# A change to a kernel

A Trainium2 kernel in Tile for eight cores. Each change is traced through the code before it is run; then its result is given, and at the end why.

## The kernel

This version passes the check below. Lines that stand in the diff are not repeated here, as marked.

~~~python
import numpy as np
from concourse import bass, mybir
BF = mybir.dt.bfloat16
F32 = mybir.dt.float32
AF = mybir.ActivationFunctionType
ALU = mybir.AluOpType
NT = 8
G = 2
TPG = NT // G
GT = TPG * 128
SHIFT = 28.0
def input_shard_spec():
    return {
        "x": (("core_a", "core_b", "hbm"), None, None),
        "ctx_2048": (("core_a", "core_b", "hbm"), None, None),
    }
def kernel(tc, ins, outs):
    nc = tc.nc
    out = outs[0]
    W = {k.replace("L1_xattn_", ""): v for k, v in ins.items()}
    pools = [
        tc.tile_pool(name="const", bufs=1),
# ... lines 23 to 30 stand in the diff
    const, work, ptp, small, vp, qk, t2k, psum = [p.__enter__() for p in pools]
    load = {"act": 0.0, "dve": 0.0}
    def ps_f32():
        return psum.tile([128, 2, 512], F32, tag="ps", name="ps")
    def ps_bf():
        return psum.tile([128, 2, 1024], BF, tag="ps", name="ps")
    def ca(n):
        load["act"] += n * 0.833 + 60
    def cd(n, r=1.0):
        load["dve"] += n * 1.042 / r + 68
    def evac(o, i, n, bf=False):
        a = load["act"] + n * 0.833 + 60
        d = load["dve"] + n * 1.042 / (2 if bf else 1) + 68
        if a <= d:
            nc.scalar.copy(o, i)
            load["act"] = a
        else:
            nc.vector.tensor_copy(out=o, in_=i)
            load["dve"] = d
    ident_d = nc.inline_tensor(np.eye(128, dtype=np.float32), name="ident_c")
    mk = np.zeros((128, 4), np.float32)
    for p in range(128):
        mk[p, (p % 32) // 8] = 1.0
    mask_d = nc.inline_tensor(mk, name="mask_c")
    ident = const.tile([128, 128], BF, name="ident")
# ... lines 56 to 110 stand in the diff
    wv1 = load_w160("a1_wv", 1280)
    wo1 = load_wo("a1_wo")
    wk2 = load_w256("a2_wk", 1280)
    wv2 = load_w256("a2_wv", 1280)
    wq2 = load_w160("a2_wq", 1280)
    wo2 = load_wo("a2_wo")
    wf1 = load_w160("ff_w1", 1280)
# ... lines 118 to 134 stand in the diff
        width = raw.shape[2]
        ps = ps_bf()
        for k in range(nk):
            kw = min(128, width - 128 * k)
            nc.tensor.transpose(ps[0:kw, 0, k * 256 : k * 256 + 128], raw[:, 0, 128 * k : 128 * k + kw], ident[:])
            nc.tensor.transpose(ps[0:kw, 0, k * 256 + 128 : k * 256 + 256], raw[:, 1, 128 * k : 128 * k + kw], ident[:])
        for k in range(nk):
            kw = min(128, width - 128 * k)
            if kw < 128:
                nc.vector.memset(t[:, k, :].bitcast(F32), 0.0)
            nc.vector.tensor_copy(out=t[0:kw, k, 0:160], in_=ps[0:kw, 0, k * 256 : k * 256 + 160])
            nc.vector.tensor_copy(
                out=t[0:kw, k, 160:256].rearrange("p (r c) -> p r c", r=3),
# ... lines 148 to 171 stand in the diff
        for i in range(TPG):
            xt = xres[:, g * TPG + i, :]
            nc.vector.tensor_scalar(out=nh[:, i, 0:160], in0=xt, scalar1=mv[:, i, 0:1], scalar2=rstd[:, i : i + 1],
                                    op0=ALU.subtract, op1=ALU.mult)
            nc.gpsimd.tensor_copy(out=nh[:, i, 160:256].rearrange("p (r c) -> p r c", r=3),
                                  in_=nh[:, i, 128:160].unsqueeze(1).broadcast_to([128, 3, 32]))
            cd(250)
        ps = ps_bf()
        for k in range(2):
            for i in range(TPG):
                nc.tensor.transpose(ps[:, k, i * 128 : i * 128 + 128], nh[:, i, 128 * k : 128 * k + 128], ident[:])
        nT = work.tile([128, 2, GT], BF, name="nT", bufs=3)
        c = 2 * (li - 1)
        nc.vector.tensor_scalar(out=nT[:, 0, :], in0=ps[:, 0, 0:GT], scalar1=vcol[:, c : c + 1], scalar2=vcol[:, c + 1 : c + 2],
                                op0=ALU.mult, op1=ALU.add)
# ... lines 187 to 418 stand in the diff
        for g in range(G):
            cc.remote_dma_broadcast_einops(ev[g][:], y[g][:].rearrange("p a b -> p (a b)"), remote_sem=cc.sems[g], repeat="R p f -> S p R f")
        for g in range(G):
            cc.wait_inc(cc.sems[g], 16, acquire=[ev[g][:]])
    for g in range(G):
        for r in range(8):
            nc.sync.dma_start(out=of[:, r, g * TPG : g * TPG + TPG], in_=ev[g][:, r].rearrange("t (p c) -> t p c", c=160))
    for p in reversed(pools):
        p.__exit__(None, None, None)
~~~

## The check

Each version is built for the chip and then run in the instruction-level simulator with its race detector on. The run must end, and the outputs must be finite and agree with the reference within bounds. A version can fail by a data race, a semaphore race, a deadlock, NaN or inf, wrong values, a read of memory that it has not written, or a refusal by the build. The simulator fills memory that was never written with NaN and refuses most reads of bytes that still belong to an earlier tile. Tile gives a tile its slot at its first write; tiles of one tag take their slots in the order in which the code first writes them, while other ready work may be reordered; a deadlock over slots is found when the kernel is built. The race detector takes semaphore waits and drains, with what follows from them, as order. Queue order serves between TensorE's matmuls and transposes, except in the row-tile case below; on another engine it does not order a compute instruction's write after an earlier compute instruction's read, whatever the distance. It also counts as data races, when nothing orders them, two engines on one PSUM bank and 32-partition quadrant, reads included; two matmuls from different row tiles of one tiling mode into one bank and quadrant; and two Pool instructions in which different Q7 cores both read or both write the same 16 partitions, the cores being counted from each operand's start partition. A wait on an engine's compute instruction covers its earlier compute instructions. Most reads of SBUF or PSUM bytes last written under another tensor's name are refused, padding included.

## Change 1, to the kernel above

~~~diff
--- before.py
+++ after.py
@@ -23,8 +23,8 @@
         tc.tile_pool(name="work", bufs=2),
         tc.tile_pool(name="pt", bufs=4),
         tc.tile_pool(name="small", bufs=4),
-        tc.tile_pool(name="vp", bufs=11),
-        tc.tile_pool(name="qk", bufs=5),
+        tc.tile_pool(name="vp", bufs=3),
+        tc.tile_pool(name="qk", bufs=4),
         tc.tile_pool(name="t2k", bufs=6),
         tc.tile_pool(name="psum", bufs=4, space=bass.MemoryType.PSUM),
     ]
@@ -56,55 +56,54 @@
     nc.gpsimd.dma_start(ident[:], ident_d[:])
     mask = const.tile([128, 4], F32, name="mask")
     nc.gpsimd.dma_start(mask[:], mask_d[:])
-    xin = const.tile([128, NT, 160], BF, name="xin")
-    cin = const.tile([128, NT, 256], BF, name="cin")
     xf = W["x"][:].rearrange("b s c -> (b s) c").rearrange("(p t) c -> t p c", t=128)
     cf = W["ctx_2048"][:].rearrange("b s c -> (b s) c").rearrange("(p t) c -> t p c", t=128)
     w0 = {}
+    cin = [const.tile([128, TPG, 256], BF, name=f"cin{g}") for g in range(G)]
+    xin = [const.tile([128, TPG, 160], BF, name=f"xin{g}") for g in range(G)]
     for nm, kk in (("Wk", 256), ("Wq", 160), ("Wv", 256), ("Wo", 160)):
         w0[nm] = const.tile([128, 2, kk], BF, name="raw" + nm)
-        nc.vector.memset(w0[nm][:].bitcast(F32), 0.0)
-    nc.sync.dma_start(out=cin[:, 0:4], in_=cf[:, 0:4])
+        nc.vector.memset(w0[nm][:, 1, :].bitcast(F32), 0.0)
+    nc.sync.dma_start(out=cin[0][:], in_=cf[:, 0:TPG])
     for nm in ("Wk", "Wq", "Wv", "Wo"):
         src = W["L0_xattn_" + nm]
         nc.scalar.dma_start(out=w0[nm][:, 0, :], in_=src[0:128, :])
         nc.scalar.dma_start(out=w0[nm][0:32, 1, :], in_=src[128:160, :])
-    nc.sync.dma_start(out=xin[:, 0:4], in_=xf[:, 0:4])
-    nc.sync.dma_start(out=cin[:, 4:8], in_=cf[:, 4:8])
-    nc.sync.dma_start(out=xin[:, 4:8], in_=xf[:, 4:8])
+        if nm == "Wk":
+            nc.sync.dma_start(out=xin[0][:], in_=xf[:, 0:TPG])
+    nc.sync.dma_start(out=cin[1][:], in_=cf[:, TPG:NT])
+    nc.sync.dma_start(out=xin[1][:], in_=xf[:, TPG:NT])
     vec = const.tile([16, 256], BF, name="vec")
     nc.vector.memset(vec[:].bitcast(F32), 0.0)
-    for i, nm in enumerate(("ln1_g", "ln1_b", "ln2_g", "ln2_b", "ln3_g", "ln3_b")):
-        nc.gpsimd.dma_start(vec[i : i + 1, 0:160], W[nm][:].unsqueeze(0))
-        nc.gpsimd.dma_start(
-            vec[i : i + 1, 160:256].rearrange("o (r c) -> o r c", r=3),
-            W[nm][128:160].unsqueeze(0).unsqueeze(0).broadcast_to([1, 3, 32]),
-        )
-    nc.gpsimd.dma_start(vec[6:16, 0:128], W["ff_b1"][:].rearrange("(r c) -> r c", r=10))
     def bcast_row(nm):
         t = const.tile([128, 160], BF, name="bc_" + nm)
         nc.gpsimd.dma_start(t[:], W[nm][:].unsqueeze(0).broadcast_to([128, 160]))
         return t
     b_o0 = bcast_row("L0_xattn_bo")
+    for i, nm in enumerate(("ln1_g", "ln1_b", "ln2_g", "ln2_b", "ln3_g", "ln3_b")):
+        nc.sync.dma_start(vec[i : i + 1, 0:160], W[nm][:].unsqueeze(0))
+        nc.sync.dma_start(
+            vec[i : i + 1, 160:256].rearrange("o (r c) -> o r c", r=3),
+            W[nm][128:160].unsqueeze(0).unsqueeze(0).broadcast_to([1, 3, 32]),
+        )
+    nc.sync.dma_start(vec[6:16, 0:128], W["ff_b1"][:].rearrange("(r c) -> r c", r=10))
     b_a1 = bcast_row("a1_bo")
     b_a2 = bcast_row("a2_bo")
     b_f2 = bcast_row("ff_b2")
     def load_w160(nm, n):
-        t = const.tile([128, 2, n], BF, name="w_" + nm)
-        nc.vector.memset(t[:, 1, :].bitcast(F32), 0.0)
-        nc.sync.dma_start(out=t[:, 0, :], in_=W[nm][0:128, :])
-        nc.sync.dma_start(out=t[0:32, 1, :], in_=W[nm][128:160, :])
-        return t
+        t = const.tile([128, n], BF, name="w_" + nm)
+        u = const.tile([128, n], BF, name="wt_" + nm)
+        nc.sync.dma_start(out=t[:], in_=W[nm][0:128, :])
+        for r in range(4):
+            nc.sync.dma_start(out=u[32 * r : 32 * r + 32, :], in_=W[nm][128:160, :])
+        return t, u
     def load_w256(nm, n):
         t = const.tile([128, 2, n], BF, name="w_" + nm)
         nc.sync.dma_start(out=t[:], in_=W[nm][:].rearrange("(k p) n -> p k n", p=128))
         return t
     def load_wo(nm):
-        t = const.tile([128, 5, 2, 160], BF, name="w_" + nm)
-        v = W[nm][:].rearrange("(t j h d) c -> j d t h c", t=5, j=2, h=2)
-        for j in range(2):
-            for h in range(2):
-                nc.sync.dma_start(out=t[64 * j : 64 * j + 64, :, h, :], in_=v[j][:, :, h, :])
+        t = const.tile([128, 10, 160], BF, name="w_" + nm)
+        nc.sync.dma_start(out=t[:], in_=W[nm][:].rearrange("(k p) n -> p k n", p=128))
         return t
     wq1 = load_w160("a1_wq", 1280)
     wk1 = load_w160("a1_wk", 1280)
@@ -118,17 +117,19 @@
     wf2 = const.tile([128, 5, 160], BF, name="wf2")
     nc.sync.dma_start(out=wf2[:], in_=W["ff_w2"][:].rearrange("(k p) n -> p k n", p=128))
     v0blk = const.tile([128, NT * 2, 10, 18], BF, name="v0blk")
-    nc.gpsimd.memset(v0blk[:], 0.0)
+    nc.gpsimd.memset(v0blk[:].bitcast(F32), 0.0)
     nc.gpsimd.memset(v0blk[0:64, :, :, 8:9], 1.0)
     nc.gpsimd.memset(v0blk[64:128, :, :, 17:18], 1.0)
-    v1t = {}
-    v2t = {}
-    K2 = {}
-    pv = ps_bf()
-    nc.tensor.transpose(pv[:, 0, 0:16], vec[:, 0:128], ident[0:16, 0:16])
-    nc.tensor.transpose(pv[:, 0, 16:32], vec[:, 128:256], ident[0:16, 0:16])
+    NPT = 6
+    ptb = [const.tile([128, 8, 128], BF, name=f"ptb{i}") for i in range(NPT)]
+    for t in ptb:
+        nc.gpsimd.memset(t[:].bitcast(F32), 0.0)
+    ptn = [0]
+    epsc = const.tile([128, 1], F32, name="epsc")
+    nc.vector.memset(epsc[:], 1e-5)
+    shc = const.tile([128, 1], F32, name="shc")
+    nc.vector.memset(shc[:], -SHIFT)
     vcol = const.tile([128, 32], F32, name="vcol")
-    nc.vector.tensor_copy(out=vcol[:], in_=pv[:, 0, 0:32])
     def wT(nm, nk):
         t = const.tile([128, nk, 256], BF, name="T" + nm)
         raw = w0[nm]
@@ -148,24 +149,21 @@
                 in_=ps[0:kw, 0, k * 256 + 128 : k * 256 + 160].unsqueeze(1).broadcast_to([kw, 3, 32]),
             )
         return t
-    kT0 = wT("Wk", 2)
-    qT0 = wT("Wq", 2)
-    vT0 = wT("Wv", 2)
-    oT0 = wT("Wo", 2)
     xres = const.tile([128, NT, 160], F32, name="xres")
     y = [const.tile([128, TPG, 160], BF, name=f"y{g}") for g in range(G)]
-    ctxT = const.tile([128, 2, NT * 128], BF, name="ctxT")
-    def layer_norm(g, li):
+    ctxT = [const.tile([128, 2, GT], BF, name=f"ctxT{g}") for g in range(G)]
+    T0 = {}
+    st = [dict() for _ in range(G)]
+    def layer_norm(g, li, bias):
         mv = small.tile([128, TPG, 2], F32, name="mv")
         for i in range(TPG):
-            st = small.tile([128, 6], F32, name="st")
-            nc.vector.bn_stats(out=st[:], in_=xres[:, g * TPG + i, :])
-            nc.vector.bn_aggr(out=mv[:, i, :], in_=st[:])
+            sx = small.tile([128, 6], F32, name="st")
+            nc.vector.bn_stats(out=sx[:], in_=xres[:, g * TPG + i, :])
+            nc.vector.bn_aggr(out=mv[:, i, :], in_=sx[:])
             cd(160)
             cd(10)
         lnv = small.tile([128, TPG], F32, name="lnv")
-        eps = epsc[:]
-        nc.scalar.activation(lnv[:], mv[:, :, 1], AF.Ln, bias=eps)
+        nc.scalar.activation(lnv[:], mv[:, :, 1], AF.Ln, bias=epsc[:])
         rstd = small.tile([128, TPG], F32, name="rstd")
         nc.scalar.activation(rstd[:], lnv[:], AF.Exp, scale=-0.5)
         nh = t2k.tile([128, TPG, 256], BF, name="nh", tag="t2k")
@@ -187,232 +185,347 @@
         nc.scalar.activation(nT[:, 1, :], ps[:, 1, 0:GT], AF.Identity, scale=vcol[:, 16 + c : 17 + c], bias=vcol[:, 17 + c : 18 + c])
         cd(512, 2)
         ca(720)
-        return nT
-    epsc = const.tile([128, 1], F32, name="epsc")
-    nc.vector.memset(epsc[:], 1e-5)
-    shc = const.tile([128, 1], F32, name="shc")
-    nc.vector.memset(shc[:], -SHIFT)
-    def proj_T(dst, w, srcs, off=0):
-        for c in range(0, 10, 2):
-            ps = ps_f32()
-            for cc in range(2):
-                for k in range(2):
-                    nc.tensor.matmul(ps[:, cc, 0:GT], w[:, k, (c + cc) * 128 : (c + cc) * 128 + 128], srcs(k),
-                                     start=(k == 0), stop=(k == 1))
-            evac(dst[:, c : c + 2, off : off + GT], ps[:, :, 0:GT], 2 * GT)
-    def proj_V(vt, w, srcs, g):
-        for i in range(TPG):
-            vt[g * TPG + i] = vp.tile([128, 20, 65], BF, name="vt", tag="vt")
-            nc.gpsimd.memset(vt[g * TPG + i][:, :, 64:65], 1.0)
-            for lo, hi in ((0, 16), (16, 20)):
-                ps = ps_f32()
-                for bk in range((hi - lo + 7) // 8):
-                    h0 = lo + 8 * bk
-                    h1 = min(hi, h0 + 8)
-                    for k in range(2):
-                        nc.tensor.matmul(ps[:, bk, 0 : (h1 - h0) * 64], srcs(k, i), w[:, k, h0 * 64 : h1 * 64],
-                                         start=(k == 0), stop=(k == 1))
-                n = hi - lo
-                if n == 16:
-                    evac(vt[g * TPG + i][:, lo:hi, 0:64], ps[:].rearrange("p b (h d) -> p (b h) d", d=64), 1024)
-                else:
-                    evac(vt[g * TPG + i][:, lo:hi, 0:64], ps[:, 0, 0:256].rearrange("p (h d) -> p h d", d=64), 256)
-    def attn_tile(QT, KT, koff, vt, i, wo, bias, p):
-        ot = work.tile([128, 2, 10, 64], BF, name="On")
-        for jh in range(2):
-            ps = ps_f32()
-            for j5 in range(5):
-                j = jh * 5 + j5
-                for bp in range(2):
-                    t0 = i * 128 + bp * 64
-                    for hp in range(2):
-                        r = slice(64 * hp, 64 * hp + 64)
-                        nc.tensor.matmul(ps[64 * bp : 64 * bp + 64, hp, j5 * 64 : j5 * 64 + 64],
-                                         KT[r, j, koff + t0 : koff + t0 + 64], QT[r, j, t0 : t0 + 64], start=True, stop=True)
-            pt = ptp.tile([128, 2, 320], BF, name="pt")
-            nc.scalar.activation(pt[:], ps[:, :, 0:320], AF.Exp, bias=shc[:], scale=0.125)
-            ca(750)
-            po = ps_f32()
-            for j5 in range(5):
-                j = jh * 5 + j5
-                for hp in range(2):
-                    for bp in range(2):
-                        r = slice(64 * bp, 64 * bp + 64)
-                        nc.tensor.matmul(po[64 * hp : 64 * hp + 64, bp, j5 * 65 : j5 * 65 + 65],
-                                         pt[r, hp, j5 * 64 : j5 * 64 + 64], vt[r, 2 * j + hp, :], start=True, stop=True)
-            pov = po[:, :, 0:325].rearrange("p b (j d) -> p b j d", d=65)
-            rz = small.tile([128, 2, 5], F32, name="rz")
-            nc.vector.reciprocal(out=rz[:], in_=pov[:, :, :, 64])
-            for bp in range(2):
-                nc.vector.tensor_tensor(out=ot[:, bp, jh * 5 : jh * 5 + 5, :], in0=pov[:, bp, :, 0:64],
-                                        in1=rz[:, bp, :].unsqueeze(2).broadcast_to([128, 5, 64]), op=ALU.mult)
-                cd(320)
-            cd(60)
-        pst = ps_bf()
-        for b in range(2):
-            for t in range(5):
-                nc.tensor.transpose(pst[:, b, t * 128 : t * 128 + 128],
-                                    ot[:, b, 2 * t : 2 * t + 2, :].rearrange("p j d -> p (j d)"), ident[:])
-        OT = work.tile([128, 10, 2, 64], BF, name="OT")
-        for b in range(2):
-            evac(OT[:, :, b, :], pst[:, b, 0:640].rearrange("p (t q) -> p t q", q=64), 640, True)
-        pw = ps_f32()
-        for th in range(10):
-            nc.tensor.matmul(pw[:, 0, 0:160], OT[:, th, :, :].rearrange("p b q -> p (b q)"), wo[:, th // 2, th % 2, :],
-                             start=(th == 0), stop=(th == 9))
-        nc.vector.tensor_tensor(out=xres[:, p, :], in0=pw[:, 0, 0:160], in1=xres[:, p, :], op=ALU.add)
-        cd(160)
-    def add_bias(g, b):
         for i in range(TPG):
             p = g * TPG + i
-            nc.gpsimd.tensor_tensor(out=xres[:, p, :], in0=xres[:, p, :], in1=b[:], op=ALU.add)
-    def layer0(g):
-        xr = t2k.tile([128, TPG, 256], BF, name="xr", tag="t2k")
+            nc.gpsimd.tensor_tensor(out=xres[:, p, :], in0=xres[:, p, :], in1=bias[:], op=ALU.add)
+        st[g]["nT"] = nT
+    def unit160(items, srcs):
+        n = len(items)
+        tiles = [ps_f32() for _ in range((n + 1) // 2)]
+        banks = [tiles[b // 2][:, b % 2, :] for b in range(n)]
+        for b, (lhs, rhs, lt, rt, w) in enumerate(items):
+            nc.tensor.matmul(banks[b][:, 0:w], lhs, rhs, start=True, stop=False)
+        for b, (lhs, rhs, lt, rt, w) in enumerate(items):
+            nc.tensor.matmul(banks[b][:, 0:w], lt, rt, start=False, stop=True)
+        return tiles
+    def projT_unit(g, chunks):
+        nT = st[g]["nT"]
+        items = []
+        for b, (dst, dc, (w, wt), c) in enumerate(chunks):
+            r = slice(32 * b, 32 * b + 32)
+            cs = slice(c * 128, c * 128 + 128)
+            items.append((w[:, cs], nT[:, 0, :], wt[r, cs], nT[r, 1, :], GT))
+        tiles = unit160(items, None)
+        for t, ps in enumerate(tiles):
+            prs = chunks[2 * t : 2 * t + 2]
+            (d0, c0, _, _) = prs[0]
+            if len(prs) == 2 and prs[1][0] is d0 and prs[1][1] == c0 + 1:
+                evac(d0[:, c0 : c0 + 2, :], ps[:], 1024)
+            else:
+                for k, (d, c, _, _) in enumerate(prs):
+                    evac(d[:, c, :], ps[:, k, :], 512)
+    def projV_unit(g, V, wv, h0, h1):
+        nT = st[g]["nT"]
+        w, wt = wv
+        items = []
+        cs = slice(h0 * 64, h1 * 64)
+        for i in range(TPG):
+            r = slice(32 * i, 32 * i + 32)
+            ts = slice(128 * i, 128 * i + 128)
+            items.append((nT[:, 0, ts], w[:, cs], nT[r, 1, ts], wt[r, cs], (h1 - h0) * 64))
+        tiles = unit160(items, None)
+        for t, ps in enumerate(tiles):
+            for k in range(2):
+                if h1 - h0 == 8:
+                    break
+            n = (h1 - h0) * 64
+            evac_v(V, 2 * t, h0, h1, ps)
+    def evac_v(V, i0, h0, h1, ps):
+        n = (h1 - h0) * 64
+        evac(V[:, i0 : i0 + 2, h0:h1, 0:64], ps[:, :, 0:n].rearrange("p b (h d) -> p b h d", d=64), 2 * n)
+    def new_v():
+        V = vp.tile([128, TPG, 20, 65], BF, name="V", tag="V")
+        nc.gpsimd.memset(V[:, :, :, 64:65], 1.0)
+        return V
+    def new_qk():
+        return qk.tile([128, 10, GT], BF, name="QK", tag="qk")
+    def seg_qkv1(g):
+        d = st[g]
+        def first():
+            d["Q"], d["K"], d["V"] = new_qk(), new_qk(), new_v()
+        chunks = [("Q", c) for c in range(10)] + [("K", c) for c in range(10)]
+        segs = []
+        for u in range(5):
+            def f(u=u):
+                if u == 0:
+                    first()
+                projT_unit(g, [(d[n], c, wq1 if n == "Q" else wk1, c) for n, c in chunks[4 * u : 4 * u + 4]])
+            segs.append(f)
+        for h0, h1 in ((0, 8), (8, 16), (16, 20)):
+            segs.append(lambda h0=h0, h1=h1: projV_unit(g, d["V"], wv1, h0, h1))
+        return segs
+    def seg_q2(g):
+        d = st[g]
+        segs = []
+        for cs in (range(0, 4), range(4, 8), range(8, 10)):
+            def f(cs=cs):
+                if cs[0] == 0:
+                    d["Q"] = new_qk()
+                projT_unit(g, [(d["Q"], c, wq2, c) for c in cs])
+            segs.append(f)
+        return segs
+    def seg_kv2(g):
+        d = st[g]
+        segs = []
+        for c in range(0, 10, 2):
+            def f(c=c):
+                if c == 0:
+                    d["K2"], d["V2"] = new_qk(), new_v()
+                ps = ps_f32()
+                for cc in range(2):
+                    for k in range(2):
+                        nc.tensor.matmul(ps[:, cc, :], wk2[:, k, (c + cc) * 128 : (c + cc) * 128 + 128], ctxT[g][:, k, :],
+                                         start=(k == 0), stop=(k == 1))
+                evac(d["K2"][:, c : c + 2, :], ps[:], 1024)
+            segs.append(f)
+        for h0, h1 in ((0, 8), (8, 16), (16, 20)):
+            for i0 in (0, 2):
+                def f(h0=h0, h1=h1, i0=i0):
+                    ps = ps_f32()
+                    n = (h1 - h0) * 64
+                    for b in range(2):
+                        i = i0 + b
+                        for k in range(2):
+                            nc.tensor.matmul(ps[:, b, 0:n], ctxT[g][:, k, 128 * i : 128 * i + 128], wv2[:, k, h0 * 64 : h1 * 64],
+                                             start=(k == 0), stop=(k == 1))
+                    evac_v(d["V2"], i0, h0, h1, ps)
+                segs.append(f)
+        return segs
+    def seg_attn(g, Kn, Vn, wo):
+        d = st[g]
+        pj = [(i, j) for i in range(TPG) for j in range(10)]
+        loc = {}
+        def S(u):
+            ps = ps_f32()
+            pt = ptb[ptn[0] % NPT]
+            ptn[0] += 1
+            for s, (i, j) in enumerate(pj[4 * u : 4 * u + 4]):
+                for hp in range(2):
+                    r = slice(64 * hp, 64 * hp + 64)
+                    nc.tensor.matmul(ps[:, hp, 128 * s : 128 * s + 128], d[Kn][r, j, 128 * i : 128 * i + 128],
+                                     d["Q"][r, j, 128 * i : 128 * i + 128], start=True, stop=True)
+                    loc[(i, 2 * j + hp)] = (pt, 4 * hp + s)
+            v = ps[:].rearrange("p b (s q) -> p (b s) q", q=128)
+            for bp in range(2):
+                r = slice(64 * bp, 64 * bp + 64)
+                nc.scalar.activation(pt[r, :, r], v[r, :, r], AF.Exp, bias=shc[r, :], scale=0.125)
+                ca(512)
+        def PV(i):
+            on = work.tile([128, 20, 64], BF, name="On")
+            d[("on", i)] = on
+            for hh in range(2):
+                po = ps_f32()
+                for k in range(10):
+                    h = 10 * hh + k
+                    pt, sl = loc[(i, h)]
+                    nc.tensor.matmul(po[:, k // 5, (k % 5) * 65 : (k % 5) * 65 + 65], pt[:, sl, :], d[Vn][:, i, h, :], start=True, stop=True)
+                pov = po[:, :, 0:325].rearrange("p b (j d) -> p b j d", d=65)
+                rz = small.tile([128, 2, 5], F32, name="rz")
+                nc.vector.reciprocal(out=rz[:], in_=pov[:, :, :, 64])
+                nc.vector.tensor_tensor(out=on[:, 10 * hh : 10 * hh + 10, :].rearrange("p (b j) d -> p b j d", b=2), in0=pov[:, :, :, 0:64],
+                                        in1=rz[:].unsqueeze(3).broadcast_to([128, 2, 5, 64]), op=ALU.mult)
+                cd(640)
+                cd(60)
+        def T(i):
+            on = d[("on", i)]
+            ps = ps_bf()
+            for j in range(10):
+                nc.tensor.transpose(ps[:, j // 5, (j % 5) * 128 : (j % 5) * 128 + 128], on[:, 2 * j : 2 * j + 2, :].rearrange("p j d -> p (j d)"), ident[:])
+            OT = work.tile([128, 10, 128], BF, name="OT")
+            evac(OT[:].rearrange("p (b j) q -> p b j q", b=2), ps[:, :, 0:640].rearrange("p b (j q) -> p b j q", q=128), 1280, True)
+            d[("OT", i)] = OT
+        def WO(i):
+            p = g * TPG + i
+            pw = ps_f32()
+            for j in range(10):
+                nc.tensor.matmul(pw[:, 0, 0:160], d[("OT", i)][:, j, :], wo[:, j, :], start=(j == 0), stop=(j == 9))
+            nc.vector.tensor_tensor(out=xres[:, p, :], in0=pw[:, 0, 0:160], in1=xres[:, p, :], op=ALU.add)
+            cd(160)
+        return [
+            lambda: S(0), lambda: S(1), lambda: S(2), lambda: PV(0),
+            lambda: S(3), lambda: S(4), lambda: (T(0), PV(1)),
+            lambda: S(5), lambda: (S(6), WO(0)), lambda: (S(7), T(1)), lambda: PV(2),
+            lambda: (S(8), WO(1)), lambda: (S(9), T(2)), lambda: PV(3),
+            lambda: WO(2), lambda: (T(3)), lambda: WO(3),
+        ]
+    def seg_l0(g):
+        d = st[g]
         p0 = g * TPG
-        nc.gpsimd.tensor_copy(out=xr[:, :, 0:160], in_=xin[:, p0 : p0 + TPG, :])
-        for r in range(3):
-            nc.gpsimd.tensor_copy(out=xr[:, :, 160 + 32 * r : 192 + 32 * r], in_=xin[:, p0 : p0 + TPG, 128:160])
-        for i in range(TPG):
-            nc.gpsimd.tensor_tensor(out=xres[:, p0 + i, :], in0=xin[:, p0 + i, :], in1=b_o0[:], op=ALU.add)
-        ps = ps_bf()
-        for k in range(2):
+        def a0():
+            xr = t2k.tile([128, TPG, 256], BF, name="xr", tag="t2k")
+            nc.gpsimd.tensor_copy(out=xr[:, :, 0:160], in_=xin[g][:])
+            for r in range(3):
+                nc.gpsimd.tensor_copy(out=xr[:, :, 160 + 32 * r : 192 + 32 * r], in_=xin[g][:, :, 128:160])
             for i in range(TPG):
-                nc.tensor.transpose(ps[:, k, i * 128 : i * 128 + 128], cin[:, p0 + i, 128 * k : 128 * k + 128], ident[:])
-        evac(ctxT[:, :, g * GT : g * GT + GT], ps[:, :, 0:GT], 1024, True)
-        ps = ps_bf()
-        for k in range(2):
-            for i in range(TPG):
-                nc.tensor.transpose(ps[:, k, i * 128 : i * 128 + 128], xr[:, i, 128 * k : 128 * k + 128], ident[:])
-        xT = t2k.tile([128, 2, GT], BF, name="xT", tag="t2k")
-        evac(xT[:], ps[:, :, 0:GT], 1024, True)
-        k0 = t2k.tile([128, 2, GT], BF, name="k0", tag="t2k")
-        q0 = t2k.tile([128, 2, GT], BF, name="q0", tag="t2k")
-        for dst, w, src, off in ((k0, kT0, ctxT, g * GT), (q0, qT0, xT, 0)):
+                nc.gpsimd.tensor_tensor(out=xres[:, p0 + i, :], in0=xin[g][:, i, :], in1=b_o0[:], op=ALU.add)
+            ps = ps_bf()
+            for k in range(2):
+                for i in range(TPG):
+                    nc.tensor.transpose(ps[:, k, i * 128 : i * 128 + 128], cin[g][:, i, 128 * k : 128 * k + 128], ident[:])
+            evac(ctxT[g][:], ps[:, :, 0:GT], 1024, True)
+            ps = ps_bf()
+            for k in range(2):
+                for i in range(TPG):
+                    nc.tensor.transpose(ps[:, k, i * 128 : i * 128 + 128], xr[:, i, 128 * k : 128 * k + 128], ident[:])
+            xT = t2k.tile([128, 2, GT], BF, name="xT", tag="t2k")
+            evac(xT[:], ps[:, :, 0:GT], 1024, True)
+            d["xT"] = xT
+        def kq(which):
+            w, src = (T0["Wk"], ctxT[g]) if which == "k0" else (T0["Wq"], d["xT"])
+            dst = t2k.tile([128, 2, GT], BF, name=which, tag="t2k")
             ps = ps_f32()
             for c in range(2):
                 for k in range(2):
-                    nc.tensor.matmul(ps[:, c, 0:GT], w[:, k, c * 128 : c * 128 + 128], src[:, k, off : off + GT],
-                                     start=(k == 0), stop=(k == 1))
+                    nc.tensor.matmul(ps[:, c, 0:GT], w[:, k, c * 128 : c * 128 + 128], src[:, k, :], start=(k == 0), stop=(k == 1))
             evac(dst[:], ps[:, :, 0:GT], 1024)
-        km = work.tile([128, 2, 2 * TPG, 4, 64], BF, name="km", tag="km", bufs=2)
-        for c in range(2):
-            for v in range(4):
-                nc.vector.tensor_scalar(out=km[:, c, :, v, :], in0=k0[:, c, :].rearrange("p (b k) -> p b k", k=64), scalar1=mask[:, v : v + 1], scalar2=None, op0=ALU.mult)
-                cd(200)
-        ps = ps_f32()
-        for b in range(2 * TPG):
+            d[which] = dst
+            if which == "k0":
+                km = work.tile([128, 2, 2 * TPG, 4, 64], BF, name="km", tag="km", bufs=2)
+                for c in range(2):
+                    for v in range(4):
+                        nc.vector.tensor_scalar(out=km[:, c, :, v, :], in0=dst[:, c, :].rearrange("p (b k) -> p b k", k=64),
+                                                scalar1=mask[:, v : v + 1], scalar2=None, op0=ALU.mult)
+                        cd(200)
+                d["km"] = km
+        def v0():
+            ps = ps_f32()
+            for b in range(2 * TPG):
+                for hp in range(2):
+                    for k in range(2):
+                        nc.tensor.matmul(ps[64 * hp : 64 * hp + 64, b // 4, (b % 4) * 80 : (b % 4) * 80 + 80],
+                                         ctxT[g][:, k, b * 64 : b * 64 + 64],
+                                         T0["Wv"][:, k, 0:160].rearrange("p (j h d) -> p h j d", h=2, d=8)[:, hp],
+                                         start=(k == 0), stop=(k == 1))
             for hp in range(2):
+                for bb in range(2):
+                    evac(v0blk[64 * hp : 64 * hp + 64, g * 2 * TPG + 4 * bb : g * 2 * TPG + 4 * bb + 4, :, 9 * hp : 9 * hp + 8].rearrange("p b j d -> p (b j) d"),
+                         ps[64 * hp : 64 * hp + 64, bb, 0:320].rearrange("p (bj d) -> p bj d", d=8), 320)
+        def s0(i, half):
+            km, q0 = d["km"], d["q0"]
+            pts = d.setdefault(("pts", i), {})
+            ps = ps_f32()
+            pt = ptp.tile([128, 2, 320], BF, name="pt")
+            for bk in range(2):
+                rg = 2 * half + bk
+                r = slice(32 * rg, 32 * rg + 32)
+                slots = [(bp, 2 * rg + v) for bp in range(2) for v in range(2)] + [(half, 8 + bk)]
+                for s, (bp, jj) in enumerate(slots):
+                    t0 = i * 128 + bp * 64
+                    c = 0 if jj < 8 else 1
+                    v = jj % 2
+                    nc.tensor.matmul(ps[:, bk, s * 64 : s * 64 + 64], km[r, c, 2 * i + bp, 2 * v : 2 * v + 2, :].rearrange("p v k -> p (v k)"),
+                                     q0[r, c, t0 : t0 + 64], start=True, stop=True)
+                    pts[(bp, jj)] = pt[:, bk, s * 64 : s * 64 + 64]
+            nc.scalar.activation(pt[:], ps[:, :, 0:320], AF.Exp, scale=float(1.0 / np.sqrt(8.0)))
+            ca(640)
+        def pv0(i0):
+            po = ps_f32()
+            for i in (i0, i0 + 1):
+                for (bp, jj), sl in sorted(d[("pts", i)].items(), key=lambda z: (z[0][1], z[0][0])):
+                    nc.tensor.matmul(po[64 * bp : 64 * bp + 64, i % 2, jj * 18 : jj * 18 + 18],
+                                     sl, v0blk[:, 2 * (p0 + i) + bp, jj, :], start=True, stop=True)
+            pov = po[:, :, 0:180].rearrange("p b (h d) -> p b h d", d=9)
+            rz = small.tile([128, 2, 20], F32, name="rz0")
+            nc.vector.reciprocal(out=rz[:], in_=pov[:, :, :, 8])
+            cd(240)
+            if i0 == 0:
+                d["on0"] = t2k.tile([128, TPG, 256], BF, name="on0", tag="t2k")
+                nc.gpsimd.memset(d["on0"][:, :, 160:256], 0.0)
+            nc.vector.tensor_tensor(out=d["on0"][:, i0 : i0 + 2, 0:160].rearrange("p b (h d) -> p b h d", d=8), in0=pov[:, :, :, 0:8],
+                                    in1=rz[:].unsqueeze(3).broadcast_to([128, 2, 20, 8]), op=ALU.mult)
+            cd(320)
+        def t0():
+            on = d["on0"]
+            ps = ps_bf()
+            for k in range(2):
+                for i in range(TPG):
+                    nc.tensor.transpose(ps[:, k, i * 128 : i * 128 + 128], on[:, i, 128 * k : 128 * k + 128], ident[:])
+            oT = t2k.tile([128, 2, GT], BF, name="oT", tag="t2k")
+            evac(oT[:], ps[:, :, 0:GT], 1024, True)
+            d["oT"] = oT
+        def wo0():
+            pw = ps_f32()
+            for i in range(TPG):
                 for k in range(2):
-                    nc.tensor.matmul(ps[64 * hp : 64 * hp + 64, b // 4, (b % 4) * 80 : (b % 4) * 80 + 80],
-                                     ctxT[:, k, g * GT + b * 64 : g * GT + b * 64 + 64],
-                                     vT0[:, k, 0:160].rearrange("p (j h d) -> p h j d", h=2, d=8)[:, hp],
-                                     start=(k == 0), stop=(k == 1))
-        for hp in range(2):
-            for bb in range(2):
-                evac(v0blk[64 * hp : 64 * hp + 64, g * 2 * TPG + 4 * bb : g * 2 * TPG + 4 * bb + 4, :, 9 * hp : 9 * hp + 8].rearrange("p b j d -> p (b j) d"),
-                     ps[64 * hp : 64 * hp + 64, bb, 0:320].rearrange("p (bj d) -> p bj d", d=8), 320)
-        po = ps_f32()
+                    nc.tensor.matmul(pw[:, i // 2, (i % 2) * 160 : (i % 2) * 160 + 160], d["oT"][:, k, i * 128 : i * 128 + 128],
+                                     T0["Wo"][:, k, 0:160], start=(k == 0), stop=(k == 1))
+            nc.vector.tensor_tensor(out=xres[:, p0 : p0 + 4, :].rearrange("p (b i) c -> p b i c", b=2),
+                                    in0=pw[:, :, 0:320].rearrange("p b (i c) -> p b i c", c=160),
+                                    in1=xres[:, p0 : p0 + 4, :].rearrange("p (b i) c -> p b i c", b=2), op=ALU.add)
+            cd(640)
+        segs = [a0, lambda: kq("k0"), lambda: kq("q0"), v0]
         for i in range(TPG):
-            pts = {}
             for half in range(2):
-                ps = ps_f32()
-                pt = ptp.tile([128, 2, 320], BF, name="pt")
-                for bk in range(2):
-                    rg = 2 * half + bk
-                    r = slice(32 * rg, 32 * rg + 32)
-                    slots = [(bp, 2 * rg + v) for bp in range(2) for v in range(2)] + [(half, 8 + bk)]
-                    for s, (bp, jj) in enumerate(slots):
-                        t0 = i * 128 + bp * 64
-                        c = 0 if jj < 8 else 1
-                        v = jj % 2
-                        nc.tensor.matmul(ps[:, bk, s * 64 : s * 64 + 64], km[r, c, 2 * i + bp, 2 * v : 2 * v + 2, :].rearrange("p v k -> p (v k)"),
-                                         q0[r, c, t0 : t0 + 64], start=True, stop=True)
-                        pts[(bp, jj)] = pt[:, bk, s * 64 : s * 64 + 64]
-                nc.scalar.activation(pt[:], ps[:, :, 0:320], AF.Exp, scale=float(1.0 / np.sqrt(8.0)))
-                ca(640)
-            for (bp, jj), sl in sorted(pts.items(), key=lambda z: (z[0][1], z[0][0])):
-                nc.tensor.matmul(po[64 * bp : 64 * bp + 64, i // 2, (i % 2) * 180 + jj * 18 : (i % 2) * 180 + jj * 18 + 18],
-                                 sl, v0blk[:, 2 * (p0 + i) + bp, jj, :], start=True, stop=True)
-        pov = po[:, :, 0:360].rearrange("p b (h d) -> p b h d", d=9)
-        rz = small.tile([128, 2, 40], F32, name="rz0")
-        nc.vector.reciprocal(out=rz[:], in_=pov[:, :, :, 8])
-        cd(480)
-        on = t2k.tile([128, TPG, 256], BF, name="on0", tag="t2k")
-        nc.gpsimd.memset(on[:, :, 160:256], 0.0)
-        for b in range(2):
-            for ii in range(2):
-                nc.vector.tensor_tensor(out=on[:, 2 * b + ii, 0:160].rearrange("p (h d) -> p h d", d=8),
-                                        in0=pov[:, b, 20 * ii : 20 * ii + 20, 0:8],
-                                        in1=rz[:, b, 20 * ii : 20 * ii + 20].unsqueeze(2).broadcast_to([128, 20, 8]), op=ALU.mult)
-                cd(160)
-        ps = ps_bf()
-        for k in range(2):
-            for i in range(TPG):
-                nc.tensor.transpose(ps[:, k, i * 128 : i * 128 + 128], on[:, i, 128 * k : 128 * k + 128], ident[:])
-        oT = t2k.tile([128, 2, GT], BF, name="oT", tag="t2k")
-        evac(oT[:], ps[:, :, 0:GT], 1024, True)
-        pw = ps_f32()
-        for i in range(TPG):
-            for k in range(2):
-                nc.tensor.matmul(pw[:, i // 2, (i % 2) * 160 : (i % 2) * 160 + 160], oT[:, k, i * 128 : i * 128 + 128],
-                                 oT0[:, k, 0:160], start=(k == 0), stop=(k == 1))
-        for b in range(2):
-            nc.vector.tensor_tensor(out=xres[:, p0 + 2 * b : p0 + 2 * b + 2, :], in0=pw[:, b, 0:320].rearrange("p (i c) -> p i c", c=160),
-                                    in1=xres[:, p0 + 2 * b : p0 + 2 * b + 2, :], op=ALU.add)
-            cd(320)
-    def kv2(g):
-        K2[g] = qk.tile([128, 10, GT], BF, name="K2", tag="qk")
-        proj_T(K2[g], wk2, lambda k: ctxT[:, k, g * GT : g * GT + GT])
-        proj_V(v2t, wv2, lambda k, i: ctxT[:, k, (g * TPG + i) * 128 : (g * TPG + i) * 128 + 128], g)
-    def block1(g):
-        nT = layer_norm(g, 1)
-        add_bias(g, b_a1)
-        QT = qk.tile([128, 10, GT], BF, name="QT", tag="qk")
-        KT = qk.tile([128, 10, GT], BF, name="KT", tag="qk")
-        proj_T(QT, wq1, lambda k: nT[:, k, :])
-        proj_T(KT, wk1, lambda k: nT[:, k, :])
-        proj_V(v1t, wv1, lambda k, i: nT[:, k, i * 128 : i * 128 + 128], g)
-        for i in range(TPG):
-            attn_tile(QT, KT, 0, v1t[g * TPG + i], i, wo1, None, g * TPG + i)
-    def block2(g):
-        nT = layer_norm(g, 2)
-        add_bias(g, b_a2)
-        QT = qk.tile([128, 10, GT], BF, name="QT", tag="qk")
-        proj_T(QT, wq2, lambda k: nT[:, k, :])
-        for i in range(TPG):
-            attn_tile(QT, K2[g], 0, v2t[g * TPG + i], i, wo2, None, g * TPG + i)
-    def ff(g):
-        nT = layer_norm(g, 3)
-        add_bias(g, b_f2)
-        aT = work.tile([128, 5, GT], BF, name="aT", tag="km", bufs=2)
-        for c in range(5):
-            ps = ps_f32()
-            for q, ch in ((0, c + 5), (1, c)):
-                for k in range(2):
-                    nc.tensor.matmul(ps[:, q, 0:GT], wf1[:, k, ch * 128 : ch * 128 + 128], nT[:, k, :], start=(k == 0), stop=(k == 1))
-            gt = work.tile([128, GT], BF, name="gt")
-            nc.scalar.activation(gt[:], ps[:, 0, 0:GT], AF.Gelu, bias=vcol[:, 6 + 5 + c : 7 + 5 + c])
-            ca(650)
-            nc.vector.scalar_tensor_tensor(out=aT[:, c, :], in0=ps[:, 1, 0:GT], scalar=vcol[:, 6 + c : 7 + c], in1=gt[:],
-                                           op0=ALU.add, op1=ALU.mult)
-            cd(580)
-        for i in range(TPG):
+                segs.append(lambda i=i, half=half: s0(i, half))
+            if i == 1:
+                segs.append(lambda: pv0(0))
+        segs += [lambda: pv0(2), t0, wo0]
+        return segs
+    def seg_ff(g):
+        d = st[g]
+        def f1(cs):
+            nT = d["nT"]
+            w, wt = wf1
+            items = []
+            b = 0
+            for c in cs:
+                for ch in (c + 5, c):
+                    r = slice(32 * b, 32 * b + 32)
+                    s = slice(ch * 128, ch * 128 + 128)
+                    items.append((w[:, s], nT[:, 0, :], wt[r, s], nT[r, 1, :], GT))
+                    b += 1
+            tiles = unit160(items, None)
+            for c, ps in zip(cs, tiles):
+                gt = work.tile([128, GT], BF, name="gt")
+                nc.scalar.activation(gt[:], ps[:, 0, :], AF.Gelu, bias=vcol[:, 11 + c : 12 + c])
+                ca(650)
+                nc.vector.scalar_tensor_tensor(out=d["aT"][:, c, :], in0=ps[:, 1, :], scalar=vcol[:, 6 + c : 7 + c], in1=gt[:],
+                                               op0=ALU.add, op1=ALU.mult)
+                cd(580)
+        def f2(i):
             p = g * TPG + i
             pw = ps_f32()
             for c in range(5):
-                nc.tensor.matmul(pw[:, 0, 0:160], aT[:, c, i * 128 : i * 128 + 128], wf2[:, c, :], start=(c == 0), stop=(c == 4))
+                nc.tensor.matmul(pw[:, 0, 0:160], d["aT"][:, c, i * 128 : i * 128 + 128], wf2[:, c, :], start=(c == 0), stop=(c == 4))
             nc.vector.tensor_tensor(out=y[g][:, i, :], in0=pw[:, 0, 0:160], in1=xres[:, p, :], op=ALU.add)
             cd(160)
-    for g in range(G):
-        layer0(g)
-    for g in range(G):
-        kv2(g)
-    for g in range(G):
-        block1(g)
-    for g in range(G):
-        block2(g)
-    for g in range(G):
-        ff(g)
+        def first():
+            d["aT"] = work.tile([128, 5, GT], BF, name="aT", tag="km", bufs=2)
+            f1((0, 1))
+        return [first, lambda: f1((2, 3)), lambda: f1((4,))] + [lambda i=i: f2(i) for i in range(TPG)]
+    def run(a, b=()):
+        a, b = list(a), list(b)
+        n, m = len(a), len(b)
+        ib = 0
+        for k, f in enumerate(a):
+            f()
+            while ib < m and (ib + 1) * n <= (k + 1) * m:
+                b[ib]()
+                ib += 1
+        for f in b[ib:]:
+            f()
+    with tc.manual_schedule(engines={mybir.EngineType.PE}):
+        pv = ps_bf()
+        nc.tensor.transpose(pv[:, 0, 0:16], vec[:, 0:128], ident[0:16, 0:16])
+        nc.tensor.transpose(pv[:, 0, 16:32], vec[:, 128:256], ident[0:16, 0:16])
+        nc.vector.tensor_copy(out=vcol[:], in_=pv[:, 0, 0:32])
+        for nm in ("Wk", "Wq", "Wv", "Wo"):
+            T0[nm] = wT(nm, 2)
+        la, lb = seg_l0(0), seg_l0(1)
+        run(la[0:4])
+        run(la[4:], lb[0:8])
+        layer_norm(0, 1, b_a1)
+        run(seg_qkv1(0), lb[8:])
+        layer_norm(1, 1, b_a1)
+        run(seg_attn(0, "K", "V", wo1), seg_qkv1(1))
+        layer_norm(0, 2, b_a2)
+        run(seg_attn(1, "K", "V", wo1), seg_kv2(0) + seg_q2(0))
+        layer_norm(1, 2, b_a2)
+        run(seg_attn(0, "K2", "V2", wo2), seg_kv2(1) + seg_q2(1))
+        layer_norm(0, 3, b_f2)
+        run(seg_attn(1, "K2", "V2", wo2), seg_ff(0))
+        layer_norm(1, 3, b_f2)
+        run(seg_ff(1))
     of = out[:].rearrange("b s c -> (b s) c").rearrange("(r p t) c -> t r p c", t=128, r=8)
     ev = [qk.tile([128, 8, TPG * 160], BF, name="ev", tag="qk") for g in range(G)]
     with tc.collective(replica_groups=[list(range(8))], shared_outs=[e[:] for e in ev], sems=G) as cc:
~~~

### Trace

1. The hunks, in order.
   - Pools: `vp` 11→3, `qk` 5→4.
   - Loads: `cin`/`xin` split per group; only `[:, 1, :]` of the raw weights is cleared; `vec` DMAs move to `nc.sync`; `load_w160` returns `[128, n]` tiles `t` and `u`; `load_wo` uses `(k p)`.
   - Constants: `v0blk` cleared as F32; six `ptb` tiles of `[128, 8, 128]`; `epsc`, `shc` moved.
   - `ctxT` split per group; `layer_norm` takes the bias.
   - The body becomes segments: `unit160`, block-diagonal attention through `ptb`, layer 0, feed-forward, and `run` interleaving two lists under `manual_schedule` of PE.

2. Raw weights. Does `raw[:, 1, ...]` have unwritten bytes? Rows 0..127 of chunk 1 are cleared, then rows 0..31 are loaded. Chunk 0 gets all 128 rows from `src[0:128, :]`. Every byte that the transposes read has a writer. `v0blk` ends in 18 bf16, 9 words, so its bitcast is whole.

3. `unit160`. Item b writes bank b, first with 128 rows (`start=True`), then with `wt[r, cs]` and `nT[r, 1, :]`, r = 32b..32b+31. `u` is loaded at each of the four row groups. `nh` columns 160:256 repeat channels 128..159, so `nT[:, 1, :]` holds them in each group too. Do two 32-row tiles share a bank? Four items give row groups 0..3 in banks 0..3, one group per bank. The 128-row matmul is of another tiling mode, and its rows include those of the small tile. The accumulation opens once per bank and nothing else opens there before the second pass.

4. Attention indices. Unit u carries pairs 4u..4u+3. PV(0) needs pairs 0..9, units 0..2; PV(1) units 2..4; PV(2) units 5..7; PV(3) units 7..9. The list issues S(2) before PV(0), S(4) before PV(1), S(7) before PV(2) and S(9) before PV(3). With six buffers S(6) rewrites unit 0's after PV(0), and S(8) rewrites unit 2's after PV(1). The ring closes. `pt[r, :, r]` writes the two diagonal 64 blocks; the rest stays zero from the Pool memset. In S, row tile hp writes bank hp only.
   Head 10·hh+5b+j in `on` matches `loc`, and T's column block j matches `wo[:, j, :]`, row 128j+p. The old split `(t j h d)` gives the same row, 256t+128j+64h+d.

5. `ptp` slots, four of tag `pt`. In `run(la[4:], lb[0:8])` n = 12 and m = 8. `lb[4]`, group 1's s0(0,0), comes after k = 7, since 60 ≤ 64. The writes after pv0(0) are A(2,0), A(2,1), A(3,0), B(0,0), then A(3,1), a fifth. Is that a slot deadlock? pv0(2) goes `for i in (i0, i0 + 1)`: its i = 2 matmuls read only A(2,0) and A(2,1). PE, in order, runs the score matmuls of A(3,1) and B(0,1) into two PSUM slots, takes a third for `po`, and does i = 2. That releases two `pt` slots, which A(3,1) and B(0,1) take. Three of four PSUM slots suffice, so there is no cycle. B(1,0) and B(1,1) follow after pv0(2) has released the rest.

6. `qk` and `V` slots. Q0, K0, Q1, K1 fill four. K2_0 and the second Q0 are written beside group 1's attention, after group 0's has been issued in full; they take the slots of Q0 and K0. Group 1 repeats this one run later, and `ev` then takes two freed slots. V needs V0, V1, V2_0, and V2_1 reuses V0's slot after its attention. `t2k`, `nT`, `On`, `OT` and `km` each have their readers issued before the slot is needed again. No deadlock follows.

7. Operand forms. `tensor_tensor` now takes three free dimensions, such as `[128, 2, 5, 64]`; the Trainium skill gives `s3s3d3_tt` three 3-D patterns. PSUM supplies one input only in each. The moved `vec` DMAs run on HWDGE, which cannot cast; the dtype of these vectors is not printed, but the weights already go into BF tiles by sync.

8. Space. Does +12288 for `ptb` fit in what `qk` gave up? Bytes per partition, in `const`, padded to 32:
   - `ident` 256, `mask` 32, `cin` 4096, `xin` 2560, raw weights 1024+640+1024+640 = 3328, `vec` 512, bias rows 4·320 = 1280: 12064.
   - five w160 pairs 5·5120 = 25600, two w256 10240, two wo 6400, `wf2` 1600: 43840, running 55904.
   - `v0blk` 5760, `ptb` 6·2048 = 12288, `epsc`, `shc`, `vcol` 192: running 74144.
   - transposed weights 4096, `xres` 5120, `y` 2560, `ctxT` 4096: 90016.

9. The other pools.
   - `work`: nT 3·2048 = 6144, On 5120, OT 5120, km 2·8192 = 16384, gt 2048: 34816.
   - `ptp` 4·1280 = 5120.
   - `small`: (32·4 + 64 + 160)·4 = 1408.
   - `vp`: 3·10400 = 31200.
   - `qk`: 4·10240 = 40960.
   - `t2k`: 6·2048 = 12288.
   - Sum: 90016+34816+5120+1408+31200+40960+12288 = 215808.

   The Trainium skill's SBUF page gives 224 KiB active less 16 KiB of descriptor scratch, about 208 KiB, or 212992. The total is over by 2816 bytes.

10. Is the same count consistent with the passing version? There `const` is 90016−12288 = 77728, `vp` 11·2624 = 28864, `qk` 51200, `small` (32·4+64+320)·4 = 2048, and the rest is unchanged: 77728+34816+5120+2048+28864+51200+12288 = 212064. That is 928 bytes under 212992, so the limit and the count agree with a version that builds. The change adds 12288+2336 and removes 10240+640, a net 3744, more than the 928 left. No new `ptb` tile shares a tag, since each has its own name in a `bufs=1` pool.

11. Weighing. Dataflow, slot order, row tiles and indices all close. The space sum does not: 215808 against 212992, certain on every schedule and met at the build, before anything runs. The doubt is whether the usable figure, given as approximate, is a little larger. The forecast is a refusal for lack of SBUF space.

Verdict before the run: the build refuses it (chance of passing: 27 in 100).

### Result

The version was refused by the build.

~~~text
ValueError: Not enough space for pool "t2k" with 12 kb per partition, max_allocated=0 in MemoryType.SB. There was 9.09375 kb per partition left
Pool allocated at kernel.py:38
~~~

## Trying a fix

Step 9 found this. The `t2k` pool needs 12288 bytes; 9.09375 kb is 9312, so the shortfall is 2976, 160 above its figure. Repair must free that from `const`: dropping one `ptb` tile gives only 2048, dropping two gives 4096, and attention still works with four.

~~~diff
--- before.py
+++ after.py
@@ -121,5 +121,5 @@
     nc.gpsimd.memset(v0blk[0:64, :, :, 8:9], 1.0)
     nc.gpsimd.memset(v0blk[64:128, :, :, 17:18], 1.0)
-    NPT = 6
+    NPT = 4
     ptb = [const.tile([128, 8, 128], BF, name=f"ptb{i}") for i in range(NPT)]
     for t in ptb:
~~~

The pools then fit with 1120 bytes spare. A four-tile ring is safe in program order: S(3) and PV(0) use units up to 3, S(4) and S(5) rewrite units 0 and 1 after PV(0), S(6) to S(8) rewrite 2 to 4 after PV(1), S(9) rewrites 5 after PV(2). No PE instruction needs a later release. The main risk is a hidden fault, such as a cast in the moved `vec` DMAs or another rule on mixed row tiles in `unit160`. Chance of passing: 77 in 100.

The patched version passed the check.

The pass confirms that 4096 freed bytes cover the 2976 missing. "must free that from `const`" is false: `NPT = 5` with `bufs=1` on `gt` in `work` would free 3072, untested. The patch cures the fault, though it was not run on a chip. It gives up two of six `ptb` buffers.

## Why change 1 failed

The rule that a pool must fit in what the pools before it left comes from the message; the 208 KiB on the Trainium skill's SBUF page is approximate. The other pools sum to 203520, which implies a budget of 212832. The starting kernel took 212064, so its 768 spare bytes protected `t2k`, which kept `bufs=6`. The change's net growth of 3744 used them up.

On a chip. The build refuses this version, so no program exists and nothing reaches a chip.

The trace in hindsight. The forecast was right. Steps 8 to 10 decided it: the sums of 203520 without `t2k`, 215808 with it and 212064 for the starting kernel stand. Step 9's "The total is over by 2816 bytes" is false: the message gives 12288 − 9312 = 2976. The difference comes from taking "about 208 KiB" as exactly 212992. By the same figures the room before was 768, so step 10's "That is 928 bytes under 212992" is true as subtraction, but "more than the 928 left" is false as a measure of the room; the growth of 3744 exceeds both. Step 11's doubt, that the usable figure may be larger, is settled: it is smaller. The code that steps 2 to 6 and the operand forms of step 7 describe stands in the patched version, apart from the `ptb` ring, which closes with four buffers too. Step 7's vector dtype rested on unprinted facts, and the pass shows that the moved `vec` DMAs are accepted.

To carry over. When a change adds persistent tiles and trades pool `bufs` for larger tiles, add up every pool in padded bytes before and after, and compare the growth with the room that the building version had. Do not take a budget given as approximate as exact: here 212992 was 160 bytes too high.
